# A change to a kernel

A Trainium2 kernel in raw Bass. Each change is traced through the code before it is run; then its result is given, and at the end why.

## The inputs

The reference program's inputs, by name, type and shape:

~~~text
dense_ctx: float32 [2048, 16]
ids: int32 [2048, 39]
tbl_0: float32 [1000, 16]
tbl_1: float32 [125000, 16]
tbl_2: float32 [1250, 16]
tbl_3: float32 [12500, 16]
tbl_4: float32 [125000, 16]
tbl_5: float32 [1000, 16]
tbl_6: float32 [1000, 16]
tbl_7: float32 [125000, 16]
tbl_8: float32 [1250, 16]
tbl_9: float32 [1250, 16]
tbl_10: float32 [125000, 16]
tbl_11: float32 [125000, 16]
tbl_12: float32 [1000, 16]
tbl_13: float32 [12500, 16]
tbl_14: float32 [1250, 16]
tbl_15: float32 [12500, 16]
tbl_16: float32 [1000, 16]
tbl_17: float32 [1000, 16]
tbl_18: float32 [125000, 16]
tbl_19: float32 [1000, 16]
tbl_20: float32 [125000, 16]
tbl_21: float32 [1250, 16]
tbl_22: float32 [12500, 16]
tbl_23: float32 [1250, 16]
tbl_24: float32 [125000, 16]
tbl_25: float32 [1000, 16]
tbl_26: float32 [12500, 16]
tbl_27: float32 [12500, 16]
tbl_28: float32 [1000, 16]
tbl_29: float32 [12500, 16]
tbl_30: float32 [12500, 16]
tbl_31: float32 [1000, 16]
tbl_32: float32 [125000, 16]
tbl_33: float32 [125000, 16]
tbl_34: float32 [1000, 16]
tbl_35: float32 [12500, 16]
tbl_36: float32 [12500, 16]
tbl_37: float32 [12500, 16]
tbl_38: float32 [1000, 16]
W_top1: float32 [272, 512]
b_top1: float32 [512]
W_top2: float32 [512, 256]
b_top2: float32 [256]
W_top3: float32 [256, 1]
L0_rec_w0: float32 [39, 39, 128]
L0_rec_w1: float32 [39, 64, 128]
L0_rec_w2: float32 [39, 64, 128]
L0_rec_b0: float32 [128]
L0_rec_b1: float32 [128]
L0_rec_b2: float32 [128]
~~~

## The kernel

This version passes the check below. Parts that the changes do not touch are left out, as marked.

~~~python
import numpy as np
import concourse.bass as bass
from concourse import mybir
from concourse.alu_op_type import AluOpType as ALU
from contextlib import ExitStack
BATCH, FIELDS, DIM = 2048, 39, 16
MAPS = 128
HALF = MAPS // 2
ROWS = 128
GROUPS = BATCH // ROWS
CHAN = DIM // 2
COLS = ROWS * CHAN
BANK = 512
CHUNKS = 2 * GROUPS
SHIFTS = FIELDS // 2 + 1
PER0 = 3
N0 = -(-SHIFTS // PER0)
N1 = -(-FIELDS // 2)
TILES = N1 + N0 + N1
LO = 64
SPLIT = LO + FIELDS
TRIPLE = FIELDS * PER0
PERIODIC = N1 * MAPS
BACK = PERIODIC + TRIPLE + PER0 * (N0 - 1)
PICK_W = BACK + TRIPLE
D1, D2, D3, DENSE = 272, 512, 256, 16
PAIRED = range(0, N1)
SQUARED = range(N1, N1 + N0)
LAST = range(N1 + N0, TILES)
PLAN = "FVFFVFFVFFVFFVFFVFFVFGFGFGFGGVGFGFGGGGGFGVGFGGF"
LAG = 3
SUB = 2
NP, NH, NL, LATE, LZ = 5, 3, 3, 2, 4
OFFSET = 9
def layer_of(j):
    return 1 if j in PAIRED else 0 if j in SQUARED else 2
def rows_of(j):
    if j in SQUARED:
        u = j - N1
        return FIELDS * min(PER0, SHIFTS - PER0 * u)
    t = j if j in PAIRED else j - N1 - N0
    return HALF * min(2, FIELDS - 2 * t)
def rank(j, kinds):
    return sum(PLAN[i] in kinds for i in range(j))
def earlier(j, kinds, ring):
    mine = rank(j, kinds) % ring
    for i in reversed(range(j)):
        if PLAN[i] in kinds and rank(i, kinds) % ring == mine:
            return 0, i
    for i in reversed(range(TILES)):
        if PLAN[i] in kinds and rank(i, kinds) % ring == mine:
            return 1, i
class Turn:
    def __init__(self, loop, plus):
        self.loop, self.plus = loop, plus
        self.fixed, self.odd = loop is None, plus % 2
    def shift(self, n):
        return Turn(self.loop, self.plus + n)
    def number(self):
        return self.plus
    def real(self):
        return not self.fixed or 0 <= self.plus < CHUNKS
    def count(self, per, plus):
        return self.linear(2 * per, per * self.plus + plus)
    def group(self, per, plus):
        return self.linear(per, per * (self.plus // 2) + plus)
    def linear(self, per, plus):
        return plus if self.fixed else self.loop * per + plus
def turns(engine, emit, loops=GROUPS - 1):
    for j in range(TILES):
        emit(Turn(None, -1), j)
    for p in range(2 * TILES + OFFSET):
        emit(Turn(None, p // TILES), p % TILES)
    with engine.Fori(1, loops) as g:
        for p in range(OFFSET, OFFSET + 2 * TILES):
            emit(Turn(g, p // TILES), p % TILES)
    for p in range(2 * loops * TILES + OFFSET, CHUNKS * TILES + OFFSET):
        emit(Turn(None, p // TILES), p % TILES)
def build(nc, a, out):
    f32, f32r, i32 = mybir.dt.float32, mybir.dt.float32r, mybir.dt.int32
    ACT, AX = mybir.ActivationFunctionType, mybir.AxisListType
    ALL, SPLITS = "FVG", "VG"
    plan_f, plan_r = PLAN.count("F"), TILES - PLAN.count("F")
    first_r = sum(PLAN[j] in SPLITS for j in SQUARED)
    kept = nc.dram_tensor("features", (GROUPS, 128, 2 * ROWS), f32, kind="Internal").ap()
    ctx = ExitStack()
    with ctx:
        def sb(name, shape, dt=f32):
            return ctx.enter_context(nc.sbuf_tensor(name, shape, dt))
        def ps(name, banks):
            return ctx.enter_context(nc.psum_tensor(name, [128, banks * BANK], f32))
        def sem(name):
            return ctx.enter_context(nc.semaphore(name))
        spread = sb("spread", [128, N1, COLS])
# ... lines 95 to 97 left out
        pick = sb("pick", [SPLIT, PICK_W], f32r)
        ident = sb("ident", [128, 128])
        bias = sb("bias", [128, 3])
        mark = sb("mark", [128, 2])
        rows_id = sb("rows_id", [ROWS, FIELDS], i32)
        landed = sb("landed", [ROWS, FIELDS, DIM])
        rows_x = sb("rows_x", [ROWS, FIELDS, DIM])
        x_split = sb("x_split", [SPLIT, COLS], f32r)
        x_thrice = sb("x_thrice", [TRIPLE, COLS])
        maps1 = sb("maps1", [128, COLS])
        direct01 = sb("direct01", [128, COLS])
        direct2 = sb("direct2", [128, COLS])
        sums = sb("sums", [128, 2, 2, ROWS])
        feat = sb("feat", [128, 2, ROWS])
        prod = sb("prod", [128, NP, COLS])
        if plan_r:
            high = sb("high", [128, NH, COLS], f32r)
            low = sb("low", [128, NL, COLS], f32r)
        zacc = [ps("zacc_a", 2), ps("zacc_b", 2)]
        maps2 = ps("maps2", 2)
        side = [ps("side_a", 1), ps("side_b", 1)]
        s_const = sem("s_const")
        s_wload = sem("s_wload")
        s_zero = sem("s_zero")
        s_prep = sem("s_prep")
        s_fold = sem("s_fold")
        s_ids = sem("s_ids")
        s_mark = sem("s_mark")
        s_gather = sem("s_gather")
        s_rows = sem("s_rows")
        s_side = sem("s_side")
        s_high = sem("s_high")
        s_low = sem("s_low")
        s_thrice = sem("s_thrice")
        s_spread = sem("s_spread")
        s_prod = sem("s_prod")
        s_square = sem("s_square")
# ... lines 135 to 151 left out
        s_out = sem("s_out")
        def n_kind(turn, j, kinds):
            at_start = sum(PLAN[i] in kinds for i in SQUARED)
            if turn.fixed and turn.number() < 0:
                return rank(j, kinds) - rank(N1, kinds)
            if turn.fixed and turn.number() == CHUNKS - 1 and j in LAST:
                return turn.count(rank(TILES, kinds), rank(j, kinds))
            return turn.count(rank(TILES, kinds), at_start + rank(j, kinds))
        def n_tile(turn, j, plus=0):
            if turn.fixed and turn.number() < 0:
                return j - N1 + plus
            missing = N0 - LATE if turn.fixed and turn.number() == CHUNKS - 1 and j in LAST else 0
            return turn.count(TILES, N0 + LATE + j - missing + plus)
        def n_late(turn, j):
            return n_tile(turn, j, LATE)
        def tail(of):
            split = [j for j in of if PLAN[j] in SPLITS]
            return split[-1] if split and split[-1] + LATE >= of[-1] else None
        def n_whole(turn, of):
            end = tail(of)
            extra = 1 + (0 if end is None else end + LATE - of[-1])
            return n_tile(turn, of[-1], extra)
        def step_back(turn, j, n):
            for _ in range(n):
                j -= 1
                if j < 0:
                    turn, j = turn.shift(-1), TILES - 1
                    if turn.fixed and turn.number() < 0:
                        return None
                if not has(turn, j):
                    return None
            return turn, j
        def n_prod(turn, j):
            return turn.count(2 * N1, j if j in PAIRED else j - N0)
        def n_square(turn, j):
            return turn.shift(1).count(2 * N0, 2 * (j - N1))
        def n_side(turn, use):
            return turn.count(SIDES, use)
        TURN_X, THRICE, SQUARE_X, SPREAD_X = 0, 2, 4, 4 + 2 * N0
        SIDES = SPREAD_X + 2 * N1
        def has(turn, j):
            if j in SQUARED:
                return turn.shift(1).real()
            return turn.real()
        def before(turn, j, kinds, ring):
            back, i = earlier(j, kinds, ring)
            then = turn.shift(-back) if back else turn
            if then.fixed and not has(then, i):
                return before(then, i, kinds, ring) if then.number() >= 0 or i in LAST else None
            return then, i
        def slot(j, kinds, ring):
            return rank(j, kinds) % ring
        staged = spread[:, :, :].rearrange("p t c -> p (t c)")
        st0a = staged[:, 0:N0 * MAPS].rearrange("p (t s) -> p t s", s=MAPS)
        st0b = staged[:, N0 * MAPS:2 * N0 * MAPS].rearrange("p (t s) -> p t s", s=MAPS)
        st1 = staged[:, 2 * N0 * MAPS:(2 * N0 + N1) * MAPS].rearrange("p (t s) -> p t s", s=MAPS)
        st2 = staged[:, (2 * N0 + N1) * MAPS:(2 * N0 + 2 * N1) * MAPS].rearrange("p (t s) -> p t s", s=MAPS)
        st_pick = staged[0:SPLIT, 8192:8192 + PICK_W]
        at = [0]
        def mlp(parts, n):
            at[0] += n
            return staged[0:parts, at[0] - n:at[0]]
# ... lines 214 to 219 left out
        m_dense = mlp(128, GROUPS * DENSE).rearrange("p (g e) -> p g e", e=DENSE)
        m_ctx = mlp(DENSE, BATCH)
# ... lines 222 to 225 left out
        def mlp_bank(n, m):
            k = 7 * n + m
            return zacc[k % 4 // 2][:, k % 2 * BANK:(k % 2 + 1) * BANK]
        w0, w1, w2 = a["L0_rec_w0"], a["L0_rec_w1"], a["L0_rec_w2"]
        FULL = N1 - 1
        block = ctx.enter_context(nc.Block())
        @block.sync
        def _(sp):
            ids = a["ids"]
            sp.dma_start(rows_id[:, :], ids[0:ROWS, :]).then_inc(s_ids, 16)
            sp.dma_start(st_pick, a["pick"]).then_inc(s_const, 16)
            sp.dma_start(ident[:, :], a["ident"]).then_inc(s_const, 16)
            for n, b in enumerate(("L0_rec_b0", "L0_rec_b1", "L0_rec_b2")):
                sp.dma_start(bias[:, n:n + 1], a[b].rearrange("(p o) -> p o", o=1)).then_inc(s_const, 16)
# ... lines 240 to 254 left out
            with sp.Fori(1, GROUPS) as g:
                sp.wait_ge(s_gather, g * (16 * FIELDS))
                sp.dma_start(rows_id[:, :], ids[bass.ds(g * ROWS, ROWS), :]).then_inc(s_ids, 16)
            sp.wait_ge(s_prod, 2 * N1 * CHUNKS)
            wt1, wt2 = a["W_top1"], a["W_top2"]
            loads = [
# ... lines 261 to 269 left out
            PER = BANK // ROWS
            for dst, src in loads:
                sp.dma_start(dst, src, allow_slow_non_contiguous=True).then_inc(s_mlp, 16)
            for n in range(4):
                sp.wait_ge(s_kept, 16 * PER * (n + 1))
# ... lines 275 to 280 left out
        def _(pool):
            tables = [a[f"tbl_{f}"] for f in range(FIELDS)]
            nc.gpsimd.memset(mark[:, :], 0.0).then_inc(s_mark, 1)
            def gather(f):
                nc.gpsimd.indirect_dma_start(
                    out=landed[:, f, :], out_offset=None, in_=tables[f],
                    in_offset=bass.IndirectOffsetOnAxis(ap=rows_id[:, f:f + 1], axis=0),
                ).then_inc(s_gather, 16)
            def emit(turn, j):
                if turn.fixed and turn.number() == -1 and j == 0:
                    pool.wait_ge(s_ids, 16)
                    for f in range(FIELDS):
                        gather(f)
                nxt = turn.shift(3 if turn.odd else 2)
                half = FIELDS // 2 + 1
                f = j if turn.odd else half + j
                if nxt.real() and f < (half if turn.odd else FIELDS):
                    if turn.odd and j == 0:
                        pool.wait_ge(s_ids, nxt.group(16, 16))
                        pool.wait_ge(s_rows, nxt.group(1, 0))
                        pool.wait_ge(s_mark, nxt.group(1, 0))
                        nc.gpsimd.tensor_tensor(mark[:, 0:1], mark[:, 0:1], mark[:, 1:2], ALU.add
                                                ).then_inc(s_mark, 1)
                    gather(f)
                if PLAN[j] == "G" and has(turn, j):
                    h, s = slot(j, SPLITS, NH), slot(j, SPLITS, NL)
                    p, rows = slot(j, ALL, NP), rows_of(j)
                    pool.wait_ge(s_round, n_kind(turn, j, SPLITS) + 1)
                    was = before(turn, j, SPLITS, NL)
                    if was:
                        pool.wait_ge(s_mm, n_late(*was) + 1)
                    nc.gpsimd.tensor_tensor(low[0:rows, s, :], prod[0:rows, p, :], high[0:rows, h, :],
                                            ALU.subtract).then_inc(s_lowg, 1)
            turns(pool, emit, GROUPS - 2)
        @block.scalar
        def _(act):
            def take(turn, layer):
                z = zacc[(turn.odd + {1: 0, 0: 1, 2: 0}[layer]) % 2]
                b = bias[:, layer:layer + 1]
                if layer == 2:
                    act.wait_ge(s_mm, n_whole(turn, LAST))
                    if not turn.fixed or turn.number() > 0:
                        act.wait_ge(s_sum2, turn.count(1, 0))
                    nc.scalar.activation(direct2[:, :], z[:, :], ACT.Relu, bias=b).then_inc(s_z2, 1)
                    return
                if layer == 0:
                    act.wait_ge(s_mm, n_whole(turn, SQUARED))
                    if turn.real():
                        act.wait_ge(s_prod, turn.count(2 * N1, N1))
                        act.wait_ge(s_sum01, turn.count(1, 1))
                    to, keep, s = maps1, HALF, s_z0
                else:
                    act.wait_ge(s_mm, n_whole(turn, PAIRED))
                    if not turn.fixed or turn.number() > 0:
                        act.wait_ge(s_prod, turn.count(2 * N1, 0))
                        act.wait_ge(s_sum01, turn.count(1, 0))
                    to, keep, s = maps2, 0, s_z1
                nc.scalar.activation(to[0:HALF, :], z[0:HALF, :], ACT.Relu, bias=b[0:HALF, :])
                nc.scalar.activation(to[HALF:128, :], z[0:HALF, :], ACT.Relu, bias=b[0:HALF, :])
                nc.scalar.activation(direct01[keep:keep + HALF, :], z[HALF:128, :], ACT.Relu,
                                     bias=b[HALF:128, :]).then_inc(s, 1)
            def spread_tile(turn, t):
                nxt = turn.shift(1)
                rows = rows_of(t)
                for hf in range(2):
                    use = SPREAD_X + 2 * t + hf
                    act.wait_ge(s_side, n_side(nxt, use) + 1)
                    if turn.real() and hf == 0:
                        act.wait_ge(s_prod, n_prod(turn, N1 + N0 + t) + 1)
                    nc.scalar.activation(spread[0:rows, t, hf * BANK:(hf + 1) * BANK],
                                         side[use % 2][0:rows, :], ACT.Copy).then_inc(s_spread, 1)
            def emit(turn, j):
                nxt, last = turn.shift(1), turn.shift(-1)
                if turn.fixed and turn.number() == -1 and j == 0:
                    act.wait_ge(s_gather, 16 * FIELDS)
                    nc.scalar.activation(rows_x[:, :, :], landed[:, :, :], ACT.Copy).then_inc(s_rows, 1)
                    act.wait_ge(s_const, 16 * 5)
                    act.wait_ge(s_prep, 1)
                    act.wait_ge(s_zero, 2)
                if PLAN[j] in SPLITS and has(turn, j):
                    h, p, rows = slot(j, SPLITS, NH), slot(j, ALL, NP), rows_of(j)
                    if j in SQUARED:
                        act.wait_ge(s_square, n_square(turn, j) + 2)
                    else:
                        act.wait_ge(s_prod, n_prod(turn, j) + 1)
                    was = before(turn, j, SPLITS, NH)
                    if was:
                        k = PLAN[was[1]]
                        act.wait_ge(s_lowv if k == "V" else s_lowg, n_kind(*was, k) + 1)
                        act.wait_ge(s_mm, n_tile(*was) + 1)
                    nc.scalar.activation(high[0:rows, h, :], prod[0:rows, p, :], ACT.Copy
                                         ).then_inc(s_round, 1)
                if nxt.real():
                    if j in (1 + LAG, 3 + LAG):
                        hf = (j - 1 - LAG) // 2
                        act.wait_ge(s_side, n_side(nxt, TURN_X + hf) + 1)
                        nc.scalar.activation(x_split[0:FIELDS, hf * BANK:(hf + 1) * BANK],
                                             side[hf][0:FIELDS, :], ACT.Copy).then_inc(s_high, 1)
                    if j in (8 + LAG, 9 + LAG):
                        hf = j - 8 - LAG
                        act.wait_ge(s_side, n_side(nxt, THRICE + hf) + 1)
                        if turn.real():
                            act.wait_ge(s_square, turn.count(2 * N0, 2 * N0))
                        nc.scalar.activation(x_thrice[:, hf * BANK:(hf + 1) * BANK],
                                             side[hf][0:TRIPLE, :], ACT.Copy).then_inc(s_thrice, 1)
                    if j == N1 + N0 - 1 + LZ:
                        take(turn, 0)
                    t = j - N1 - N0 - LAG
                    if 0 <= t:
                        spread_tile(turn, t)
                if j < LAG and turn.real():
                    spread_tile(last, N1 - LAG + j)
                if j == N1 - 1 + LZ and turn.real():
                    take(turn, 1)
                if j == LZ - 1 and last.real():
                    take(last, 2)
                if j == 12 and not turn.odd and turn.shift(-2).real():
                    before_ = turn.shift(-2)
                    act.wait_ge(s_feat, before_.group(2, 2))
                    act.dma_start(kept[bass.ds(before_.group(1, 0), 1), :, :].rearrange("g p c -> p (g c)"),
                                  feat[:, :, :].rearrange("p w b -> p (w b)")).then_inc(s_kept, 16)
                if j == 40 and not turn.odd and turn.shift(2).real():
                    act.wait_ge(s_gather, turn.group(16 * FIELDS, 2 * 16 * FIELDS))
                    act.wait_ge(s_side, n_side(nxt, TURN_X + 1) + 1)
                    nc.scalar.activation(rows_x[:, :, :], landed[:, :, :], ACT.Copy).then_inc(s_rows, 1)
            turns(act, emit)
            act.wait_ge(s_feat, 2 * GROUPS)
            act.dma_start(kept[GROUPS - 1, :, :], feat[:, :, :].rearrange("p w b -> p (w b)")).then_inc(s_kept, 16)
            act.wait_ge(s_mlp, 16 * MLP_LOADS)
            for n in range(4):
                act.wait_ge(s_dense, n + 1)
                nc.scalar.activation(m_ctx[:, n * BANK:(n + 1) * BANK], side[n % 2][0:DENSE, :], ACT.Copy
                                     ).then_inc(s_dense_c, 1)
            for n in range(4):
                for m in range(7):
                    act.wait_ge(s_h, 7 * n + m + 1)
                    bank = mlp_bank(n, m)
                    if m < 4:
                        nc.scalar.activation(m_h1[:, n % 2, m, :], bank, ACT.Relu, bias=m_b1[:, m:m + 1]
                                             ).then_inc(s_hc, 1)
                    elif m < 6:
                        nc.scalar.activation(m_h2[:, n % 2, m - 4, :], bank, ACT.Relu, bias=m_b2[:, m - 4:m - 3]
                                             ).then_inc(s_hc, 1)
# ... lines 424 to 427 left out
        def _(dve):
            nc.vector.memset(st0b[:, 0, :], 0.0).then_inc(s_zero, 1)
            nc.vector.memset(x_split[32:64, :].bitcast(f32), 0.0).then_inc(s_zero, 1)
            dve.wait_ge(s_const, 16 * 5)
            nc.vector.tensor_copy(pick[:, :], st_pick)
            dve.wait_ge(s_wload, 16 * N_WLOADS)
            nc.vector.tensor_tensor(st0a[0:TRIPLE, 0:N0 - 1, :], st0a[0:TRIPLE, 0:N0 - 1, :], st0b[0:TRIPLE, 0:N0 - 1, :],
                                    ALU.add)
            tail = rows_of(N1 + N0 - 1)
            nc.vector.tensor_tensor(st0a[0:tail, N0 - 1, :], st0a[0:tail, N0 - 1, :], st0b[0:tail, N0 - 1, :],
                                    ALU.add).then_inc(s_fold, 1)
            dve.wait_ge(s_fold, 1)
            for j in range(TILES):
                rows = rows_of(j)
# ... lines 442 to 447 left out
            last.then_inc(s_fold, 1)
            dve.wait_ge(s_fold, 2)
            for j in range(TILES):
                rows = rows_of(j)
# ... lines 452 to 456 left out
            if plan_r:
                last.then_inc(s_fold, 1)
                dve.wait_ge(s_fold, 3)
            nc.vector.memset(sums[:, :, :, :], 0.0).then_inc(s_prep, 1)
            def low_part(turn, j):
                h, s = slot(j, SPLITS, NH), slot(j, SPLITS, NL)
                p, rows = slot(j, ALL, NP), rows_of(j)
                dve.wait_ge(s_round, n_kind(turn, j, SPLITS) + 1)
                was = before(turn, j, SPLITS, NL)
                if was:
                    dve.wait_ge(s_mm, n_late(*was) + 1)
                nc.vector.tensor_tensor(low[0:rows, s, :], prod[0:rows, p, :], high[0:rows, h, :],
                                        ALU.subtract).then_inc(s_lowv, 1)
            def product(turn, j):
                rows = rows_of(j)
                to = prod[0:rows, slot(j, ALL, NP), :]
                was = before(turn, j, ALL, NP)
                if was:
                    k = PLAN[was[1]]
                    if k == "F":
                        dve.wait_ge(s_mm, n_tile(*was) + 1)
                    else:
                        dve.wait_ge(s_lowv if k == "V" else s_lowg, n_kind(*was, k) + 1)
                if j in SQUARED:
                    u, nxt = j - N1, turn.shift(1)
                    if u == 0:
                        dve.wait_ge(s_thrice, nxt.count(2, 2))
                    for hf in range(2):
                        use = SQUARE_X + 2 * u + hf
                        dve.wait_ge(s_side, n_side(nxt, use) + 1)
                        nc.vector.tensor_tensor(to[:, hf * BANK:(hf + 1) * BANK], side[use % 2][0:rows, :],
                                                x_thrice[0:rows, hf * BANK:(hf + 1) * BANK], ALU.mult
                                                ).then_inc(s_square, 1)
                    return
                t = j if j in PAIRED else j - N1 - N0
                if j in PAIRED:
                    if t == 0:
                        dve.wait_ge(s_z0, turn.count(1, 1))
                    dve.wait_ge(s_spread, turn.count(2 * N1, 2 * t + 2))
                elif t == 0:
                    dve.wait_ge(s_z1, turn.count(1, 1))
                maps = maps1 if j in PAIRED else maps2
                nc.vector.tensor_tensor(to, spread[0:rows, t, :], maps[0:rows, :], ALU.mult).then_inc(s_prod, 1)
            def channel_sum(turn, which):
                src, ready, done = ((direct01, s_z1, s_sum01), (direct2, s_z2, s_sum2))[which]
                dve.wait_ge(ready, turn.count(1, 1))
                if not turn.odd and (not turn.fixed or turn.number() > 0):
                    dve.wait_ge(s_feat, turn.count(1, 0))
                nc.vector.tensor_reduce(sums[:, which, turn.odd, :],
                                        src[:, :].rearrange("p (d b) -> p b d", b=ROWS), AX.X, ALU.add
                                        ).then_inc(done, 1)
            def feature(turn, which):
                dve.wait_ge((s_sum01, s_sum2)[which], turn.count(1, 1))
                if which == 0 and (not turn.fixed or turn.number() > 1):
                    dve.wait_ge(s_kept, turn.group(16, 0))
                nc.vector.tensor_tensor(feat[:, which, :],
                                        sums[:, which, 0, :], sums[:, which, 1, :], ALU.add).then_inc(s_feat, 1)
            def emit(turn, j):
                nxt, last = turn.shift(1), turn.shift(-1)
                if has(turn, j):
                    product(turn, j)
                then, i = (turn, j - SUB) if j >= SUB else (last, j - SUB + TILES)
                if PLAN[i] == "V" and has(then, i):
                    low_part(then, i)
                if nxt.real() and j in (7, 8):
                    hf = j - 7
                    dve.wait_ge(s_high, nxt.count(2, hf + 1))
                    nc.vector.tensor_tensor(x_split[LO:SPLIT, hf * BANK:(hf + 1) * BANK], side[hf][0:FIELDS, :],
                                            x_split[0:FIELDS, hf * BANK:(hf + 1) * BANK], ALU.subtract
                                            ).then_inc(s_low, 1)
                if turn.real() and j == N1 + LZ + 2:
                    channel_sum(turn, 0)
                if turn.real() and turn.odd and j == N1 + LZ + 4:
                    feature(turn, 0)
                if last.real() and j == LZ + 2:
                    channel_sum(last, 1)
                if last.real() and last.odd and j == LZ + 4:
                    feature(last, 1)
            turns(dve, emit)
        @block.tensor
        def _(pe):
            def contract(turn, j):
# ... lines 539 to 543 left out
                if first and layer == 1:
                    pe.wait_ge(s_z0, turn.count(1, 1))
                    if not turn.fixed or turn.number() > 0:
                        pe.wait_ge(s_z1, turn.count(1, 0))
                if first and layer == 0 and turn.real():
                    if not turn.fixed or turn.number() > 0:
                        pe.wait_ge(s_z2, turn.count(1, 0))
                if first and layer == 2:
                    pe.wait_ge(s_z1, turn.count(1, 1))
                def mm(hf, w, x, start, stop):
                    return nc.tensor.matmul(z[:, hf * BANK:(hf + 1) * BANK], w, x[:, hf * BANK:(hf + 1) * BANK],
                                            start=start, stop=stop)
                if PLAN[j] == "F":
                    if j in SQUARED:
                        pe.wait_ge(s_square, n_square(turn, j) + 2)
                    else:
                        pe.wait_ge(s_prod, n_prod(turn, j) + 1)
                    x = prod[0:rows, slot(j, ALL, NP), :]
                    for hf in range(2):
                        done = mm(hf, w_plain[0:rows, rank(j, "F"), :], x, first, last)
                else:
                    h, r = slot(j, SPLITS, NH), rank(j, SPLITS)
                    pe.wait_ge(s_round, n_kind(turn, j, SPLITS) + 1)
                    for hf in range(2):
                        mm(hf, w_low[0:rows, r, :], high[0:rows, h, :], first, False)
# ... lines 569 to 571 left out
            def contract_low(turn, j):
                layer, rows, k = layer_of(j), rows_of(j), PLAN[j]
                z = zacc[(turn.odd + {1: 0, 0: 1, 2: 0}[layer]) % 2]
                s, r = slot(j, SPLITS, NL), rank(j, SPLITS)
                last = j == tail({1: PAIRED, 0: SQUARED, 2: LAST}[layer])
                pe.wait_ge(s_lowv if k == "V" else s_lowg, n_kind(turn, j, k) + 1)
                for hf in range(2):
                    cols = slice(hf * BANK, (hf + 1) * BANK)
                    done = nc.tensor.matmul(z[:, cols], w_high[0:rows, r, :], low[0:rows, s, cols],
                                            start=False, stop=last)
                return done
            def side_work(turn, j):
                nxt = turn.shift(1)
                if not nxt.real():
                    return
                xh = [x_split[:, hf * BANK:(hf + 1) * BANK] for hf in range(2)]
                if j in (1, 3):
                    hf = (j - 1) // 2
                    if hf == 0:
                        pe.wait_ge(s_rows, nxt.group(1, 1))
                    if turn.real():
                        pe.wait_ge(s_spread, turn.count(2 * N1, 2 * N1 - 1 + hf))
                    for d in range(CHAN // 2):
                        done = nc.tensor.matmul(side[hf][0:FIELDS, d * ROWS:(d + 1) * ROWS],
                                                rows_x[:, :, nxt.odd * CHAN + hf * CHAN // 2 + d], ident[:, :],
                                                start=d == 0, stop=d == CHAN // 2 - 1, skip_group_check=True)
                    done.then_inc(s_side, 1)
                if j in (8, 9):
                    hf = j - 8
                    pe.wait_ge(s_low, nxt.count(2, hf + 1))
                    nc.tensor.matmul(side[hf][0:TRIPLE, :],
                                     pick[:, BACK:BACK + TRIPLE], xh[hf],
                                     start=True, stop=True).then_inc(s_side, 1)
                u = j - N1 + 3
                if 0 <= u < N0:
                    sel = pick[:, PERIODIC + PER0 * u:PERIODIC + PER0 * u + TRIPLE]
                    for hf in range(2):
                        if u == 0:
                            pe.wait_ge(s_thrice, nxt.count(2, hf + 1))
                        else:
                            pe.wait_ge(s_square, nxt.count(2 * N0, 2 * u - 1 + hf))
                        nc.tensor.matmul(side[hf][0:TRIPLE, :], sel, xh[hf],
                                         start=True, stop=True).then_inc(s_side, 1)
                t = j - N1 - N0
                if 0 <= t:
                    for hf in range(2):
                        if t == 0:
                            pe.wait_ge(s_square, nxt.count(2 * N0, 2 * N0 - 1 + hf))
                        else:
                            pe.wait_ge(s_spread, nxt.count(2 * N1, 2 * t - 1 + hf))
                        nc.tensor.matmul(side[hf][:, :], pick[:, t * MAPS:(t + 1) * MAPS], xh[hf],
                                         start=True, stop=True).then_inc(s_side, 1)
            def emit(turn, j):
                if turn.fixed and turn.number() == -1 and j == 0:
                    pe.wait_ge(s_const, 16 * 5)
                    pe.wait_ge(s_prep, 1)
                if has(turn, j):
                    done = contract(turn, j)
                    then = step_back(turn, j, LATE)
                    if then and PLAN[then[1]] in SPLITS:
                        done = contract_low(*then)
                    done.then_inc(s_mm, 1)
                if turn.fixed and (turn.number(), j) in (
                        (-1, SQUARED[-1]), (CHUNKS - 1, PAIRED[-1]), (CHUNKS - 1, TILES - 1)):
                    for i in range(j - LATE + 1, j + 1):
                        if PLAN[i] in SPLITS:
                            done = contract_low(turn, i)
                        else:
                            done = nc.tensor.matmul(zacc[1 if j in SQUARED else 0][0:1, 0:1], ident[0:1, 0:1], ident[0:1, 0:1],
                                                    start=True, stop=True)
                        done.then_inc(s_mm, 1)
                side_work(turn, j)
            turns(pe, emit)
            pe.wait_ge(s_mlp, 16 * MLP_LOADS)
            for n in range(4):
                if n >= 2:
                    pe.wait_ge(s_dense_c, n - 1)
                for g in range(4):
                    done = nc.tensor.matmul(side[n % 2][0:DENSE, g * ROWS:(g + 1) * ROWS], m_dense[:, 4 * n + g, :],
                                            ident[:, :], start=g == 0, stop=g == 3, skip_group_check=True)
                done.then_inc(s_dense, 1)
            pe.wait_ge(s_z2, CHUNKS)
            for n in range(4):
                cols = slice(n * BANK, (n + 1) * BANK)
                x = m_feats[:, n * BANK // ROWS:(n + 1) * BANK // ROWS, :, :]
                for m in range(7):
                    k = 7 * n + m
                    if m == 0:
                        pe.wait_ge(s_dense_c, n + 1)
                        pe.wait_ge(s_feats[n], 16)
                    if m in (4, 6):
                        pe.wait_ge(s_hc, k)
                    elif k >= 4:
                        pe.wait_ge(s_hc, k - 3)
                    bank = mlp_bank(n, m)
                    if m < 4:
# ... lines 668 to 676 left out
                    else:
                        for q in range(2):
                            done = nc.tensor.matmul(bank[0:1, :], m_w3[:, q:q + 1], m_h2[:, n % 2, q, :],
                                                    start=q == 0, stop=q == 1)
                    done.then_inc(s_h, 1)
MLP_LOADS = 9
def w0_runs():
    runs = []
    for j in range(SHIFTS):
        u, s = divmod(j, PER0)
        cuts = sorted({0, s, FIELDS - PER0 * u, FIELDS})
        runs += [(u, s, lo, hi) for lo, hi in zip(cuts, cuts[1:])]
    return runs
W0_RUNS = w0_runs()
N_WLOADS = 4 + 2 * len(W0_RUNS) - sum(u == s == 0 for u, s, _, _ in W0_RUNS)
def selections():
    pick = np.zeros((SPLIT, PICK_W), np.float32)
    for at in (0, LO):
        for f in range(FIELDS):
            pick[at + f, f * HALF:(f + 1) * HALF] = 1.0
            pick[at + f, PERIODIC + f:BACK:FIELDS] = 1.0
            for s in range(PER0):
                pick[at + f, BACK + s * FIELDS + (f + s) % FIELDS] = 1.0
    return pick
def kernel(**inputs):
# ... lines 702 to 708 left out
    for name, x in given.items():
        arrays[f"in_{name}"] = x
        args[name] = nc.dram_tensor(f"in_{name}", x.shape, mybir.dt.from_np(x.dtype), kind="ExternalInput").ap()
    out = nc.dram_tensor("out", (BATCH, 1), mybir.dt.float32, kind="ExternalOutput").ap()
# ... lines 713 to 715 left out
~~~

## The check

Each version is built for the chip and then run in the instruction-level simulator with its race detector on. The run must end, and the outputs must be finite and agree with the reference within bounds. A version can fail by a data race, a semaphore race, a deadlock, NaN or inf, wrong values, a read of memory that it has not written, or a refusal by the build. The simulator fills memory that was never written with NaN and refuses most reads of bytes that still belong to an earlier tile.

## Change 1, to the kernel above

~~~diff
--- before.py
+++ after.py
@@ -27,10 +27,8 @@
 PAIRED = range(0, N1)
 SQUARED = range(N1, N1 + N0)
 LAST = range(N1 + N0, TILES)
-PLAN = "FVFFVFFVFFVFFVFFVFFVFGFGFGFGGVGFGFGGGGGFGVGFGGF"
-LAG = 3
-SUB = 2
-NP, NH, NL, LATE, LZ = 5, 3, 3, 2, 4
+PLAN = "FVFVFVFVFVFVFVFVFVFVFVFVFVFVFVFVFVFVFVFVFVFVFVF"
+NP, NH, NL, LATE, LZ, LAG, SUB, AHEAD = 5, 3, 3, 2, 4, 2, 2, 3
 OFFSET = 9
 def layer_of(j):
     return 1 if j in PAIRED else 0 if j in SQUARED else 2
@@ -105,6 +103,7 @@
         x_split = sb("x_split", [SPLIT, COLS], f32r)
         x_thrice = sb("x_thrice", [TRIPLE, COLS])
         maps1 = sb("maps1", [128, COLS])
+        maps2 = sb("maps2", [128, COLS])
         direct01 = sb("direct01", [128, COLS])
         direct2 = sb("direct2", [128, COLS])
         sums = sb("sums", [128, 2, 2, ROWS])
@@ -114,8 +113,7 @@
             high = sb("high", [128, NH, COLS], f32r)
             low = sb("low", [128, NL, COLS], f32r)
         zacc = [ps("zacc_a", 2), ps("zacc_b", 2)]
-        maps2 = ps("maps2", 2)
-        side = [ps("side_a", 1), ps("side_b", 1)]
+        sides = [ps("side_a", 2), ps("side_b", 2)]
         s_const = sem("s_const")
         s_wload = sem("s_wload")
         s_zero = sem("s_zero")
@@ -184,11 +182,13 @@
         def n_prod(turn, j):
             return turn.count(2 * N1, j if j in PAIRED else j - N0)
         def n_square(turn, j):
-            return turn.shift(1).count(2 * N0, 2 * (j - N1))
+            return turn.shift(1).count(N0, j - N1)
         def n_side(turn, use):
             return turn.count(SIDES, use)
-        TURN_X, THRICE, SQUARE_X, SPREAD_X = 0, 2, 4, 4 + 2 * N0
-        SIDES = SPREAD_X + 2 * N1
+        TURN_X, THRICE, SQUARE_X, SPREAD_X = 0, 1, 2, 2 + N0
+        SIDES = SPREAD_X + N1
+        def side(turn, use):
+            return sides[(turn.plus * SIDES + use) % 2]
         def has(turn, j):
             if j in SQUARED:
                 return turn.shift(1).real()
@@ -342,13 +342,11 @@
             def spread_tile(turn, t):
                 nxt = turn.shift(1)
                 rows = rows_of(t)
-                for hf in range(2):
-                    use = SPREAD_X + 2 * t + hf
-                    act.wait_ge(s_side, n_side(nxt, use) + 1)
-                    if turn.real() and hf == 0:
-                        act.wait_ge(s_prod, n_prod(turn, N1 + N0 + t) + 1)
-                    nc.scalar.activation(spread[0:rows, t, hf * BANK:(hf + 1) * BANK],
-                                         side[use % 2][0:rows, :], ACT.Copy).then_inc(s_spread, 1)
+                act.wait_ge(s_side, n_side(nxt, SPREAD_X + t) + 1)
+                if turn.real():
+                    act.wait_ge(s_prod, n_prod(turn, N1 + N0 + t) + 1)
+                nc.scalar.activation(spread[0:rows, t, :], side(nxt, SPREAD_X + t)[0:rows, :], ACT.Copy
+                                     ).then_inc(s_spread, 1)
             def emit(turn, j):
                 nxt, last = turn.shift(1), turn.shift(-1)
                 if turn.fixed and turn.number() == -1 and j == 0:
@@ -360,7 +358,7 @@
                 if PLAN[j] in SPLITS and has(turn, j):
                     h, p, rows = slot(j, SPLITS, NH), slot(j, ALL, NP), rows_of(j)
                     if j in SQUARED:
-                        act.wait_ge(s_square, n_square(turn, j) + 2)
+                        act.wait_ge(s_square, n_square(turn, j) + 1)
                     else:
                         act.wait_ge(s_prod, n_prod(turn, j) + 1)
                     was = before(turn, j, SPLITS, NH)
@@ -371,18 +369,16 @@
                     nc.scalar.activation(high[0:rows, h, :], prod[0:rows, p, :], ACT.Copy
                                          ).then_inc(s_round, 1)
                 if nxt.real():
-                    if j in (1 + LAG, 3 + LAG):
-                        hf = (j - 1 - LAG) // 2
-                        act.wait_ge(s_side, n_side(nxt, TURN_X + hf) + 1)
-                        nc.scalar.activation(x_split[0:FIELDS, hf * BANK:(hf + 1) * BANK],
-                                             side[hf][0:FIELDS, :], ACT.Copy).then_inc(s_high, 1)
-                    if j in (8 + LAG, 9 + LAG):
-                        hf = j - 8 - LAG
-                        act.wait_ge(s_side, n_side(nxt, THRICE + hf) + 1)
+                    if j == 1 + LAG:
+                        act.wait_ge(s_side, n_side(nxt, TURN_X) + 1)
+                        nc.scalar.activation(x_split[0:FIELDS, :], side(nxt, TURN_X)[0:FIELDS, :], ACT.Copy
+                                             ).then_inc(s_high, 1)
+                    if j == 8 + LAG:
+                        act.wait_ge(s_side, n_side(nxt, THRICE) + 1)
                         if turn.real():
-                            act.wait_ge(s_square, turn.count(2 * N0, 2 * N0))
-                        nc.scalar.activation(x_thrice[:, hf * BANK:(hf + 1) * BANK],
-                                             side[hf][0:TRIPLE, :], ACT.Copy).then_inc(s_thrice, 1)
+                            act.wait_ge(s_square, turn.count(N0, N0))
+                        nc.scalar.activation(x_thrice[:, :], side(nxt, THRICE)[0:TRIPLE, :], ACT.Copy
+                                             ).then_inc(s_thrice, 1)
                     if j == N1 + N0 - 1 + LZ:
                         take(turn, 0)
                     t = j - N1 - N0 - LAG
@@ -401,7 +397,7 @@
                                   feat[:, :, :].rearrange("p w b -> p (w b)")).then_inc(s_kept, 16)
                 if j == 40 and not turn.odd and turn.shift(2).real():
                     act.wait_ge(s_gather, turn.group(16 * FIELDS, 2 * 16 * FIELDS))
-                    act.wait_ge(s_side, n_side(nxt, TURN_X + 1) + 1)
+                    act.wait_ge(s_side, n_side(nxt, TURN_X) + 1)
                     nc.scalar.activation(rows_x[:, :, :], landed[:, :, :], ACT.Copy).then_inc(s_rows, 1)
             turns(act, emit)
             act.wait_ge(s_feat, 2 * GROUPS)
@@ -409,7 +405,7 @@
             act.wait_ge(s_mlp, 16 * MLP_LOADS)
             for n in range(4):
                 act.wait_ge(s_dense, n + 1)
-                nc.scalar.activation(m_ctx[:, n * BANK:(n + 1) * BANK], side[n % 2][0:DENSE, :], ACT.Copy
+                nc.scalar.activation(m_ctx[:, n * BANK:(n + 1) * BANK], sides[n % 2][0:DENSE, 0:BANK], ACT.Copy
                                      ).then_inc(s_dense_c, 1)
             for n in range(4):
                 for m in range(7):
@@ -480,19 +476,16 @@
                 if j in SQUARED:
                     u, nxt = j - N1, turn.shift(1)
                     if u == 0:
-                        dve.wait_ge(s_thrice, nxt.count(2, 2))
-                    for hf in range(2):
-                        use = SQUARE_X + 2 * u + hf
-                        dve.wait_ge(s_side, n_side(nxt, use) + 1)
-                        nc.vector.tensor_tensor(to[:, hf * BANK:(hf + 1) * BANK], side[use % 2][0:rows, :],
-                                                x_thrice[0:rows, hf * BANK:(hf + 1) * BANK], ALU.mult
-                                                ).then_inc(s_square, 1)
+                        dve.wait_ge(s_thrice, nxt.count(1, 1))
+                    dve.wait_ge(s_side, n_side(nxt, SQUARE_X + u) + 1)
+                    nc.vector.tensor_tensor(to, side(nxt, SQUARE_X + u)[0:rows, :], x_thrice[0:rows, :],
+                                            ALU.mult).then_inc(s_square, 1)
                     return
                 t = j if j in PAIRED else j - N1 - N0
                 if j in PAIRED:
                     if t == 0:
                         dve.wait_ge(s_z0, turn.count(1, 1))
-                    dve.wait_ge(s_spread, turn.count(2 * N1, 2 * t + 2))
+                    dve.wait_ge(s_spread, turn.count(N1, t + 1))
                 elif t == 0:
                     dve.wait_ge(s_z1, turn.count(1, 1))
                 maps = maps1 if j in PAIRED else maps2
@@ -518,12 +511,10 @@
                 then, i = (turn, j - SUB) if j >= SUB else (last, j - SUB + TILES)
                 if PLAN[i] == "V" and has(then, i):
                     low_part(then, i)
-                if nxt.real() and j in (7, 8):
-                    hf = j - 7
-                    dve.wait_ge(s_high, nxt.count(2, hf + 1))
-                    nc.vector.tensor_tensor(x_split[LO:SPLIT, hf * BANK:(hf + 1) * BANK], side[hf][0:FIELDS, :],
-                                            x_split[0:FIELDS, hf * BANK:(hf + 1) * BANK], ALU.subtract
-                                            ).then_inc(s_low, 1)
+                if nxt.real() and j == 3 + LAG:
+                    dve.wait_ge(s_high, nxt.count(1, 1))
+                    nc.vector.tensor_tensor(x_split[LO:SPLIT, :], side(nxt, TURN_X)[0:FIELDS, :],
+                                            x_split[0:FIELDS, :], ALU.subtract).then_inc(s_low, 1)
                 if turn.real() and j == N1 + LZ + 2:
                     channel_sum(turn, 0)
                 if turn.real() and turn.odd and j == N1 + LZ + 4:
@@ -555,7 +546,7 @@
                                             start=start, stop=stop)
                 if PLAN[j] == "F":
                     if j in SQUARED:
-                        pe.wait_ge(s_square, n_square(turn, j) + 2)
+                        pe.wait_ge(s_square, n_square(turn, j) + 1)
                     else:
                         pe.wait_ge(s_prod, n_prod(turn, j) + 1)
                     x = prod[0:rows, slot(j, ALL, NP), :]
@@ -584,43 +575,41 @@
                 nxt = turn.shift(1)
                 if not nxt.real():
                     return
-                xh = [x_split[:, hf * BANK:(hf + 1) * BANK] for hf in range(2)]
-                if j in (1, 3):
-                    hf = (j - 1) // 2
-                    if hf == 0:
-                        pe.wait_ge(s_rows, nxt.group(1, 1))
+                def pick_fields(use, first, n):
+                    for hf in range(2):
+                        cols = slice(hf * BANK, (hf + 1) * BANK)
+                        done = nc.tensor.matmul(side(nxt, use)[0:n, cols], pick[:, first:first + n],
+                                                x_split[:, cols], start=True, stop=True)
+                    done.then_inc(s_side, 1)
+                if j == 1:
+                    pe.wait_ge(s_rows, nxt.group(1, 1))
                     if turn.real():
-                        pe.wait_ge(s_spread, turn.count(2 * N1, 2 * N1 - 1 + hf))
-                    for d in range(CHAN // 2):
-                        done = nc.tensor.matmul(side[hf][0:FIELDS, d * ROWS:(d + 1) * ROWS],
-                                                rows_x[:, :, nxt.odd * CHAN + hf * CHAN // 2 + d], ident[:, :],
-                                                start=d == 0, stop=d == CHAN // 2 - 1, skip_group_check=True)
+                        pe.wait_ge(s_spread, turn.count(N1, N1 - 1))
+                    for d in range(CHAN):
+                        done = nc.tensor.matmul(side(nxt, TURN_X)[0:FIELDS, d * ROWS:(d + 1) * ROWS],
+                                                rows_x[:, :, nxt.odd * CHAN + d], ident[:, :],
+                                                start=d * ROWS % BANK == 0, stop=(d + 1) * ROWS % BANK == 0,
+                                                skip_group_check=True)
                     done.then_inc(s_side, 1)
-                if j in (8, 9):
-                    hf = j - 8
-                    pe.wait_ge(s_low, nxt.count(2, hf + 1))
-                    nc.tensor.matmul(side[hf][0:TRIPLE, :],
-                                     pick[:, BACK:BACK + TRIPLE], xh[hf],
-                                     start=True, stop=True).then_inc(s_side, 1)
-                u = j - N1 + 3
+                if j == 8:
+                    pe.wait_ge(s_low, nxt.count(1, 1))
+                    if turn.real():
+                        pe.wait_ge(s_spread, turn.count(N1, N1))
+                    pick_fields(THRICE, BACK, TRIPLE)
+                u = j - N1 + AHEAD
                 if 0 <= u < N0:
-                    sel = pick[:, PERIODIC + PER0 * u:PERIODIC + PER0 * u + TRIPLE]
-                    for hf in range(2):
-                        if u == 0:
-                            pe.wait_ge(s_thrice, nxt.count(2, hf + 1))
-                        else:
-                            pe.wait_ge(s_square, nxt.count(2 * N0, 2 * u - 1 + hf))
-                        nc.tensor.matmul(side[hf][0:TRIPLE, :], sel, xh[hf],
-                                         start=True, stop=True).then_inc(s_side, 1)
+                    if u == 1:
+                        pe.wait_ge(s_thrice, nxt.count(1, 1))
+                    elif u > 1:
+                        pe.wait_ge(s_square, nxt.count(N0, u - 1))
+                    pick_fields(SQUARE_X + u, PERIODIC + PER0 * u, TRIPLE)
                 t = j - N1 - N0
                 if 0 <= t:
-                    for hf in range(2):
-                        if t == 0:
-                            pe.wait_ge(s_square, nxt.count(2 * N0, 2 * N0 - 1 + hf))
-                        else:
-                            pe.wait_ge(s_spread, nxt.count(2 * N1, 2 * t - 1 + hf))
-                        nc.tensor.matmul(side[hf][:, :], pick[:, t * MAPS:(t + 1) * MAPS], xh[hf],
-                                         start=True, stop=True).then_inc(s_side, 1)
+                    if t < 2:
+                        pe.wait_ge(s_square, nxt.count(N0, N0 - 1 + t))
+                    else:
+                        pe.wait_ge(s_spread, nxt.count(N1, t - 1))
+                    pick_fields(SPREAD_X + t, t * MAPS, MAPS)
             def emit(turn, j):
                 if turn.fixed and turn.number() == -1 and j == 0:
                     pe.wait_ge(s_const, 16 * 5)
@@ -647,7 +636,7 @@
                 if n >= 2:
                     pe.wait_ge(s_dense_c, n - 1)
                 for g in range(4):
-                    done = nc.tensor.matmul(side[n % 2][0:DENSE, g * ROWS:(g + 1) * ROWS], m_dense[:, 4 * n + g, :],
+                    done = nc.tensor.matmul(sides[n % 2][0:DENSE, g * ROWS:(g + 1) * ROWS], m_dense[:, 4 * n + g, :],
                                             ident[:, :], start=g == 0, stop=g == 3, skip_group_check=True)
                 done.then_inc(s_dense, 1)
             pe.wait_ge(s_z2, CHUNKS)
~~~

### Trace

1. The hunks in order.
 - PLAN becomes alternating F and V with no G. LAG goes from 3 to 2, AHEAD=3 is new, and NP=5, NH=NL=3, LATE=2, LZ=4 and SUB=2 are kept.
 - `maps2` moves from PSUM to SBUF, [128, COLS].
 - `side` (two 1-bank tensors) becomes `sides` (two 2-bank tensors), chosen by `side(turn, use)`.
 - `n_square`, `SIDES`, SQUARE_X and SPREAD_X drop the factor 2 for half tiles.
 - On ACT, spread, x_split and x_thrice become one copy each. The waits on s_square, s_side, s_high and s_thrice are rescaled, and the MLP reads `sides`.
 - On DVE, the square becomes one multiply, the x_split low part becomes one subtract at j == 3+LAG, and s_spread is rescaled.
 - On PE, side_work is rewritten over `pick_fields`, with new waits.

2. Constants. N1=20, N0=7, TILES=47, PAIRED 0..19, SQUARED 20..26, LAST 27..46. PLAN is "FV" 23 times and then "F", 47 characters: even tiles are F (24), odd tiles are V (23). SIDES = 2+7+20 = 29 uses per turn, one s_side increment each.

3. Space. PSUM holds zacc 4 banks plus sides 4 banks, which is 8 of 8. In SBUF maps2 adds 4096 bytes per partition. If the left-out weight tensors hold one 512-byte row per F tile and two per split tile, the old plan (22 F, 25 split) needs 72 rows and the new one 70, so growth is about 3 KiB. Under the same assumption the sum is: spread 81920, pick 11248, small tensors 688, landed and rows_x 4992, x_split to maps2 16384, direct 8192, sums and feat 3072, prod 20480, high and low 24576, weights 35840. That is 207392 of about 212,800 usable bytes. No refusal is visible here.

4. Operand rules. The square multiply has one PSUM input (`side`) and one SBUF input (`x_thrice`), and the Trainium skill's PSUM page allows VectorE one PSUM tensor input. The product over maps2 now has two SBUF inputs, both starting at partition 0, so their quadrants agree. Each matmul in `pick_fields` writes 512 columns, one bank. TURN_X has start at d=0 and d=4, where `d * ROWS % BANK == 0`, once per bank.

5. Is a side buffer overwritten before it is read? Uses alternate, and 29 is odd, so use k follows use k-2 in the same buffer.
 - TURN_X follows spread t=18 and waits `turn.count(N1, N1 - 1)`, 19 spreads.
 - THRICE follows t=19 and waits 20 spreads.
 - Square u=0 follows TURN_X; its last reader increments s_low, already awaited at j == 8 on the same queue.
 - u=1 follows THRICE and waits s_thrice. u=2 waits s_square for one square, u=6 for five.
 - t=0 waits for 6 squares, t=1 for 7, and t=19 for 18 spreads.
 Every reuse closes. Inside the runtime loop, `turn.plus * SIDES` has the right parity because a trip advances 58 uses.

6. Does the ACT rewrite of x_split race the last readers? It waits s_side for TURN_X of nxt. PE increments that after spread t=19 of the preceding turn, and matmuls complete in program order. DVE then waits s_high. x_thrice is rewritten only after `turn.count(N0, N0)` squares. maps2 is rewritten under `s_prod >= turn.count(2 * N1, 0)`. These are ordered.

7. The s_mm counts with the new plan. tail(PAIRED)=19 gives extra 3, tail(SQUARED)=25 gives extra 2, tail(LAST)=45 gives extra 2. Each matches the step in which PE runs the low part, LATE=2 steps later. The fixed drains see (25 V, 26 F), (18 F, 19 V) and (45 V, 46 F), the same split and plain pattern as before.

8. The prod ring, NP=5, needs the same tracing, since V tiles now stand where G tiles stood. `product` waits on the tile that last held its slot, and for V it runs `dve.wait_ge(s_lowv if k == "V" else s_lowg, n_kind(*was, k) + 1)`. Within a turn that tile is j-5, whose low part DVE issues in step j-3, so the wait looks backwards and is met. Middle example: j=30 waits for tile 25, subtracted in step 27.

9. The turn boundary: 47 is not a multiple of 5. For j=0, `earlier` finds the largest i with i % 5 == 0, which is 45, in the turn before. That is only two steps back. PLAN[45] is V now; in the old plan it was G, so its low part ran on Pool. Who issues the low part of tile 45? DVE's emit does
 `if has(turn, j): product(turn, j)`
 and only afterwards
 `then, i = (turn, j - SUB) if j >= SUB else (last, j - SUB + TILES)`.
 At j=0 that gives i = 45 of the last turn. DVE would therefore wait for its own later instruction.

10. Does a special case remove this at the start? In turn 0, j=0, tile 45 of turn -1 does not exist. `before` falls back through 40, 35 and 30 to 25, which does. Its low part is issued in step 27 of turn -1, so turn 0 starts normally.

11. Turn 1, j=0 (p=47, still in the fixed prologue). `was` is (turn 0, 45). n_kind = 23*0 + 3 + rank(45)=22, which is 25, so the wait is s_lowv >= 26. Increments issued before it: 3 in turn -1 (tiles 21, 23, 25), and 22 in turn 0 (tiles 1 to 43, the last at step 45). Step 46 looks at tile 44, an F, and adds none. The count stands at 25. The 26th comes from low_part(turn 0, 45), behind this wait on DVE. With no G tile left, Pool's `s_lowg` code does nothing, and s_lowv has no other incrementer.

12. Could SUB or the high ring alter this? SUB remains 2. The ACT round of tile 45 waits only for its product and for older tiles, so it can finish, but DVE never reaches the subtract. PE then stops for lack of new products, and ACT after it. `contract` is partly left out; it cannot increment s_lowv on behalf of DVE's later subtract.

13. Weighing. The rewritten side buffers, counts and operands hold in the printed lines. The stop in step 11 is met on every schedule, early in the second real turn, since DVE waits for an increment it issues itself afterwards. No race or bad value was found ahead of it. The forecast is a deadlock.

Verdict before the run: it deadlocks (chance of passing: 3 in 100).

### Result

The version deadlocked.

~~~text
DeadlockException: Deadlock detected!
simulate(): machine quiescent with 25 timeline(s) still parked — deadlock:
  Core 0: DVE waits for an instruction of its own.
  The program has branches, so an instruction said to be still to come may never run.
  Core 0: DVE is stuck at I-2532 (EventSemaphore, just before kernel.py:492): s_lowv (Sem117) is 25 and must be >= 26. DVE I-2536 (TensorTensor, kernel.py:464) would add 1, but comes 3 instructions after this wait, on the same engine; 112 more instructions would add to it.
  Core 0: PE is stuck at I-4413 (Matmult, kernel.py:5
~~~

## Trying a fix

Steps 9 and 11 found it. The message has DVE at `s_lowv` 25, needing 26, with the adding subtract of `low_part` 3 instructions later on DVE. The repair must issue tile 45's subtract before turn 1's first product; `SUB` = 1 puts it in step 46 and leaves the plan and buffers alone.

~~~diff
--- before.py
+++ after.py
@@ -29,5 +29,5 @@
 LAST = range(N1 + N0, TILES)
 PLAN = "FVFVFVFVFVFVFVFVFVFVFVFVFVFVFVFVFVFVFVFVFVFVFVF"
-NP, NH, NL, LATE, LZ, LAG, SUB, AHEAD = 5, 3, 3, 2, 4, 2, 2, 3
+NP, NH, NL, LATE, LZ, LAG, SUB, AHEAD = 5, 3, 3, 2, 4, 2, 1, 3
 OFFSET = 9
 def layer_of(j):
~~~

Tile 45 is subtracted in step 46, so the 26th increment precedes the wait. Tile 46, reused at j=1, is F and needs only PE's contraction. The subtract now sits one step after its product and needs only ACT's round of that tile; the `low` slot it reuses was contracted steps earlier. Order and counts of `s_lowv` stay the same, and no space is added. What remains is a fault hidden in later turns or left-out lines. Chance of passing: 87 in 100.

The patched version passed the check.

The run confirms that the stop is gone and shows no second fault; the patched version was not run on a chip. The patch cures the fault and gives up one step of slack between a product and its subtract on DVE. "The repair must issue tile 45's subtract before turn 1's first product" holds only while tile 0 reuses that slot. Calling `low_part` ahead of `product` in DVE's `emit` is, by the printed lines, another place to mend it; that was not run.

## Why change 1 failed

The rule comes from the code: an engine that issues in order must not wait for a count that cannot be reached without an increment it issues itself later. Where a slot's last holder is a V tile, DVE must therefore issue that tile's subtract before the wait of the product that reuses the slot. Before the change tile 45 was G, so Pool did its subtraction and DVE could wait for it. A chip would hang too (not run): the Trainium skill's PSUM page calls VectorE's queue strict FIFO.

The trace in hindsight. Steps 9 and 11 decided it, and both hold. One detail of step 1 is wrong: ACT has no wait on s_high or s_thrice, which its copies increment; the rescaled waits on them are on DVE (both) and PE (s_thrice). Step 10's fallback through 40, 35 and 30 to 25 recounts correctly. Step 3's weight rows rest on left-out lines and were stated as an assumption; step 12 leans on the partly hidden `contract`. The result settles that the build accepts the program. The patched version, which changes only the value of `SUB`, supports the side-buffer, operand and count checks of steps 4 to 7 in the simulator.

To carry over. When a plan change moves work onto an in-order engine that also waits for that work, check the ring's wrap between turns: with a tile count that the ring does not divide, the slot's last holder can be nearer than the deferral distance allows.
